# A change to a kernel

A Trainium2 kernel in raw Bass. Each change is traced through the code before it is run; then its result is given, and at the end why.

## The inputs

From the reference program:

~~~python
kernel_name = 'mk_metaformer_d1_conv_nchw256_r4_e692e5'
~~~

The reference program's inputs, by name, type and shape:

~~~text
x: float32 [16, 64, 32, 32]
L0_conv_w1: float32 [64, 64, 2, 3]
L0_conv_gamma1: float32 [64]
L0_conv_beta1: float32 [64]
L0_conv_mean1: float32 [64]
L0_conv_var1: float32 [64]
L0_conv_w2: float32 [64, 64, 2, 3]
L0_conv_gamma2: float32 [64]
L0_conv_beta2: float32 [64]
L0_conv_mean2: float32 [64]
L0_conv_var2: float32 [64]
L0_ffn_gate_w: float32 [64, 16]
L0_ffn_gate_b: float32 [16]
L0_ffn_w1: float32 [16, 64, 128]
L0_ffn_w2: float32 [16, 64, 128]
L0_ffn_w3: float32 [16, 128, 64]
~~~

## The kernel

This version passes the check below. Parts that the changes do not touch are left out, as marked.

~~~python
from contextlib import ExitStack
import concourse.bass as bass
from concourse import mybir
ALU = mybir.AluOpType
ACT = mybir.ActivationFunctionType
AX = mybir.AxisListType
F32 = mybir.dt.float32
F32R = mybir.dt.float32r
BF16 = mybir.dt.bfloat16
F16 = mybir.dt.float16
U32 = mybir.dt.uint32
I32 = mybir.dt.int32
P = 128
# ... lines 14 to 29 left out
AT_WEIGHT, AT_TOKEN, ROW = 64, 68, 72
NOWHERE = 1 << 20
def metaformer_kernel(nc, x, w1, gamma1, beta1, mean1, var1, w2, gamma2, beta2, mean2, var2,
                      gate_w, gate_b, ffn_w1, ffn_w2, ffn_w3, out):
    B, C, H, W = x.shape
    E, D, HID = ffn_w1.shape
    _, _, KH, KW = w1.shape
    HW = H * W
    PAIRS = B // 2
# ... lines 39 to 42 left out
    TILES = 2 * CH * TPC
# ... lines 44 to 47 left out
    STRIDE = 2 * D
    PAYLOADS = 4
    LOADS = 8
# ... lines 51 to 56 left out
    assert C == D == 64 and 2 * C == P and HID == P and CH == 2 and E == 16 and TILES == 16
# ... lines 58 to 60 left out
    results = nc.dram_tensor("results", [TOKENS, D], F32, kind="Internal").ap()
    with ExitStack() as ctx:
# ... lines 63 to 66 left out
        def sem(name):
            return ctx.enter_context(nc.semaphore(name))
# ... lines 69 to 104 left out
        up_raw = sb("up_raw", [P, 2, E, HID], F32)
        up_w = sb("up_w", [P, E, 2, HID], F32R)
        down_raw = sb("down_raw", [P, E, D], F32)
        down_w = sb("down_w", [P, E, STRIDE], F16)
        blank = up_w[:, :, :, :].rearrange("p e m h -> p (e m h)").bitcast(F32)[:, 0:37 * ROW]
# ... lines 110 to 114 left out
        scales = sb("scales", [P, 2], F32)
# ... lines 116 to 166 left out
        no_row = sb("no_row", [P, LINES], F32)
        some_row = sb("some_row", [P, LINES], F32)
        lower = sb("lower", [P, LINES, LINES], F32)
        lower_count = sb("lower_count", [P, LINES], F32)
        full_before = sb("full_before", [P, LINES], F32)
        open_count = sb("open_count", [P, 1], F32)
        seat_shift = sb("seat_shift", [P, 2], F32)
        seat_full = sb("seat_full", [P, 2], F32)
        passed = sb("passed", [P, 2, LINES], F32)
        passed_count = sb("passed_count", [P, 2], F32)
        page_at = sb("page_at", [P, 2], F32)
        meets = sb("meets", [P, 2, LINES], F32)
        open_at = sb("open_at", [P, 2], F32)
        is_open = sb("is_open", [P, 2], F32)
        order = sb("order", [2, P], I32)
        on_page = sb("on_page", [P, 2, LINES], F32)
        expert_on_page = sb("expert_on_page", [P, 2, PER_LINE, LINES], F32)
        roster_f = sb("roster_f", [P, 2, PER_LINE], F32)
        roster = sb("roster", [P, 2, PER_LINE], I32)
        all_one = sb("all_one", [P, LINES], F32)
        offset = sb("offset", [P, LINES], F32)
        base = sb("base", [P, LINES], F32)
        back = sb("back", [P, LINES], F32)
        base_old = sb("base_old", [P, LINES], F32)
        page_in = [sb(f"page_in{i}", [P, BY, D + ROW], F32) for i in range(LOADS)]
        xs_hi = [sb(f"xs_hi{i}", [P, CW], F32R) for i in range(2)]
        xs_lo = [sb(f"xs_lo{i}", [P, CW], F32R) for i in range(2)]
        act_s = [xc[:, i * CW:(i + 1) * CW] for i in range(2)]
        scaled = [sq[:, CW:HW], branch1[:, CW:HW]]
        hidden = [sb(f"hidden{i}", [P, CW], F32) for i in range(2)] + [sq[:, 0:CW]]
        late = branch1[:, 0:CW].bitcast(F16)
        hidden_hi = [sb(f"hidden_hi{i}", [P, CW], F16) for i in range(2)] + [late[:, 0:CW]]
        hidden_lo = [sb(f"hidden_lo{i}", [P, CW], F16) for i in range(2)] + [late[:, CW:2 * CW]]
        low_sum = [sb(f"low_sum{i}", [P, BY, D], F32) for i in range(2)]
        result = [sb(f"result{i}", [P, BY, D], F32) for i in range(LOADS)]
        result_in = [a[:, :].rearrange("p (t d) -> p t d", d=D) for a in (*x_in, x_ln, bn_sum)]
        out_sb = [up_raw[:, i // 2, 8 * (i % 2):8 * (i % 2) + 8, :].rearrange("p e h -> p (e h)") for i in range(OUTS)]
        up = [bank(f"up{i}", 2 * CW) for i in range(2)]
        turn = [bank(f"turn{i}") for i in range(2)]
        small = bank("small")
        lines = bank("lines")
        cen = [up[0][:, c * CW:(c + 1) * CW] for c in range(CH)]
        cv = [up[1][:, c * CW:(c + 1) * CW] for c in range(CH)]
        var_ps = [small[:, n * TILES:(n + 1) * TILES] for n in range(2)]
        gate_ps = small[:, 32:32 + TILES * E]
        largest_ps = small[:, 32 + TILES * E:CW]
        chosen_ps = lines[:, (TILES + 1) * LINES:(TILES + 1) * LINES + P].bitcast(BF16)
        count_ps = lines[:, 0:TILES * LINES].rearrange("p (t l) -> p t l", l=LINES)
        rank_ps = lines[:, 0:(TILES + 1) * LINES].rearrange("p (t l) -> p t l", l=LINES)
        table_link = sem("table_link")
        bn_in, gate_in, conv_in, down_in = sem("bn_in"), sem("gate_in"), sem("conv_in"), sem("down_in")
        up_in = [sem(f"up_in{m}") for m in range(2)]
        x_loaded = [sem(f"x_loaded{i}") for i in range(2)]
        blanked = sem("blanked")
# ... lines 221 to 226 stand in the diff
        var_ready, var_read, rstd_ready = sem("var_ready"), sem("var_read"), sem("rstd_ready")
        log_made = [sem(f"log_made{n}") for n in range(2)]
        guessed = [sem(f"guessed{n}") for n in range(2)]
        refined = [sem(f"refined{n}") for n in range(2)]
        weights_placed = sem("weights_placed")
        widened, norm_ready, x_ln_ready = sem("widened"), sem("norm_ready"), sem("x_ln_ready")
        conv1_ready, relu1_ready, conv1_read = sem("conv1_ready"), sem("relu1_ready"), sem("conv1_read")
        conv2_ready, conv2_read, relu_ready, x2_ready = sem("conv2_ready"), sem("conv2_read"), sem("relu_ready"), sem("x2_ready")
        centered2, squared2, copied2 = sem("centered2"), sem("squared2"), sem("copied2")
        var2_ready, var2_read, rstd2_ready = sem("var2_ready"), sem("var2_read"), sem("rstd2_ready")
        turned_ready, channels_ready = sem("turned_ready"), sem("channels_ready")
        gate_ready, gate_read, route_link = sem("gate_ready"), sem("gate_read"), sem("route_link")
        gap_ready, gap_done = sem("gap_ready"), sem("gap_done")
        chosen_ready, chosen_turned, chosen_read = sem("chosen_ready"), sem("chosen_turned"), sem("chosen_read")
        counts_ready, hot_ready, ranks_ready, slots_ready = sem("counts_ready"), sem("hot_ready"), sem("ranks_ready"), sem("slots_ready")
        scattered = [sem(f"scattered{i}") for i in range(PAYLOADS)]
        page_loaded = [sem(f"page_loaded{i}") for i in range(LOADS)]
        rows_turned, xs_hi_ready, xs_ready = sem("rows_turned"), sem("xs_hi_ready"), sem("xs_ready")
        up_ready, silu_done, hidden_done = sem("up_ready"), sem("silu_done"), sem("hidden_done")
        scaled_done = sem("scaled_done")
        hidden_turned, hi_done, lo_done = sem("hidden_turned"), sem("hi_done"), sem("lo_done")
        down_done, low_read, result_ready = sem("down_done"), sem("low_read"), sem("result_ready")
        returned = [sem(f"returned{i}") for i in range(LOADS)]
        result_loaded = [sem(f"result_loaded{q}") for q in range(PAIRS)]
        last_loaded = [sem(f"last_loaded{c}") for c in range(CH)]
        back_ready, back_read = sem("back_ready"), sem("back_read")
        stored = [sem(f"stored{i}") for i in range(OUTS)]
        PM_IDENT, PM_MEAN, PM_GATE, PM_TABLES, PM_BN = 3, 8, 11, 18, 19
        DM_CENTER, DM_ZEROS, DM_TWICE, DM_EPS, DM_ALL = 5, 8, 10, 12, 15
        WM_LARGEST, WM_SCALES = 4, 10
        block = ctx.enter_context(nc.Block())
        def cols(c):
            return slice(c * CW, (c + 1) * CW)
        def pages_of(g):
            return min(BY, PAGES - BY * g)
        def groups_of_pair(q):
            ahead = LINES if q < KNOWN - 1 else 0
            return min(GROUPS, -(-(TILES * (q + 1) + LINES - 1 + ahead) // BY))
        EARLY = PAIRS - 3
        back_step = {TILES * q + 74 + 2 * c: (q, c) for q in range(EARLY) for c in range(CH)}
        last_down = {BY * g + pages_of(g) + LAG: g for g in range(GROUPS)}
        @block.sync
        def _(sp):
            def load(q):
                if q >= 2:
                    sp.wait_ge(x2_ready, CH * (q - 1))
                sp.dma_start(x_in[q % 2][:, :], x_pairs[q]).then_inc(x_loaded[q % 2], 16)
            load(0)
            sp.dma_start(conv_raw[0:C, :], w1.rearrange("o c i j -> o (c i j)")).then_inc(conv_in, 16)
            sp.dma_start(conv_raw[C:P, :], w2.rearrange("o c i j -> o (c i j)")).then_inc(conv_in, 16)
            for i, v in enumerate((gamma1, beta1, mean1, var1, gamma2, beta2, mean2, var2)):
                sp.dma_start(bn_rows[i:i + 1, :], v.rearrange("(one c) -> one c", one=1)).then_inc(bn_in, 16)
            sp.wait_ge(pool_made, PM_GATE)
            for half in range(2):
                sp.dma_start(gate_mat[half * D:(half + 1) * D, half, :], gate_w).then_inc(gate_in, 16)
            sp.dma_start(gate_bias[:, :], gate_b.partition_broadcast(P)).then_inc(gate_in, 16)
            load(1)
            for m, w in enumerate((ffn_w1, ffn_w2)):
                for half in range(2):
                    sp.dma_start(up_raw[half * D:(half + 1) * D, m, :, :],
                                 w.rearrange("e d h -> d e h")).then_inc(up_in[m], 16)
            sp.dma_start(down_raw[:, :, :], ffn_w3.rearrange("e h d -> h e d")).then_inc(down_in, 16)
# ... lines 289 to 300 left out
            for i in range(PAYLOADS):
                sp.wait_ge(scattered[i], 16 * TILES * len(range(i, KNOWN, PAYLOADS)))
            for g in range(GROUPS):
# ... lines 304 to 306 left out
                if g == SOON // BY:
                    for i in range(PAYLOADS):
                        sp.wait_ge(scattered[i], 16 * TILES * len(range(i, PAIRS, PAYLOADS)))
# ... lines 310 to 314 left out
                for k, row in enumerate(starts):
                    at = pages[bass.ds(row, P), :]
                    sp.dma_start(page_in[g % LOADS][:, k, D:D + ROW], at).then_inc(page_loaded[g % LOADS], 16)
                    sp.dma_start(page_in[g % LOADS][:, k, 0:D], at[:, 0:D]).then_inc(page_loaded[g % LOADS], 16)
# ... lines 319 to 332 left out
                    result_store(q)
            for q in range(EARLY, PAIRS - 1):
                all_returned(groups_of_pair(q))
                result_load(q)
            sp.wait_ge(back_ready, CH * (PAIRS - 4))
            all_returned(GROUPS)
            for c in range(CH):
                half = slice(c * TILES // 2, (c + 1) * TILES // 2)
                sp.dma_start(result_in[(PAIRS - 1) % 4][:, half, :], result_rows(PAIRS - 1)[:, half, :])\
                    .then_inc(last_loaded[c], 16)
            for i in range(OUTS):
                sp.wait_ge(stored[i], sum(16 if q < EARLY else 16 * CH for q in range(i, PAIRS, OUTS)))
        @block.gpsimd
        def _(pool):
            pool.memset(ident[:, :], 0.0).then_inc(pool_made, 1)
            pool.memset(mean_mat[:, :], 0.0).then_inc(pool_made, 1)
            pool.wait_ge(pool_made, 2)
            pool.affine_select(out=ident[:, :], in_=ident[:, :], compare_op=ALU.not_equal, fill=1.0,
                               base=0, pattern=[[-1, P]], channel_multiplier=1).then_inc(pool_made, 1)
            for half in range(2):
                pool.wait_ge(pool_made, PM_IDENT + half)
                pool.memset(mean_mat[half * C:(half + 1) * C, half * C:(half + 1) * C], 1.0 / C)\
                    .then_inc(pool_made, 1)
            pool.wait_ge(pool_made, 5)
            pool.memset(mean_col[:, :], 0.0).then_inc(pool_made, 1)
            pool.memset(minus_half[:, :], -0.5).then_inc(pool_made, 1)
            pool.wait_ge(pool_made, 7)
            pool.memset(mean_col[0:C, 0:1], 1.0 / C).then_inc(pool_made, 1)
            pool.wait_ge(pool_made, 8)
            pool.memset(mean_col[C:P, 1:2], 1.0 / C).then_inc(pool_made, 1)
            pool.wait_ge(pool_made, 9)
            pool.memset(gate_mat[:, :, :], 0.0).then_inc(pool_made, 1)
            pool.iota(rank_int[:, :], [[-1, E]], base=E, channel_multiplier=0).then_inc(pool_made, 1)
            pool.wait_ge(pool_made, PM_GATE)
            pool.iota(place_int[:, :], [[0, 1]], base=0, channel_multiplier=1).then_inc(pool_made, 1)
            pool.iota(counted[:, :], [[1, 8]], base=0, channel_multiplier=0).then_inc(pool_made, 1)
            pool.iota(token_int[:, :], [[1, TILES]], base=0, channel_multiplier=TILES).then_inc(pool_made, 1)
            pool.memset(upper[:, :], 1.0).then_inc(pool_made, 1)
            pool.wait_ge(pool_made, 15)
            pool.affine_select(out=upper[:, :], in_=upper[:, :], compare_op=ALU.is_gt, fill=0.0,
                               base=0, pattern=[[1, P]], channel_multiplier=-1).then_inc(pool_made, 1)
            pool.iota(line_int[:, :], [[1, LINES]], base=1, channel_multiplier=0).then_inc(pool_made, 1)
            pool.iota(page_row_int[:, :], [[P * P, 2]], base=0, channel_multiplier=P).then_inc(pool_made, 1)
            pool.wait_ge(dve_made, DM_EPS)
            pool.tensor_tensor(bn_tmp[:, :, 0:1], bn_tmp[:, :, 0:1],
                               minus_half[:, 0:2].unsqueeze(2), ALU.pow).then_inc(pool_made, 1)
            for j in range(PER_LINE):
                for l in range(LINES):
                    pool.memset(expert_of[:, j, l:l + 1], float(expert_on(l, j) * STRIDE)).then_inc(experts_set, 1)
            pool.wait_ge(blanked, 64)
            def scatter(q):
                pool.wait_ge(channels_ready, CH * (q + 1))
                pool.wait_ge(slots_ready, q + 1)
                for t in range(TILES):
                    pool.indirect_dma_start(
# ... lines 388 to 395 stand in the diff
                    pool.wait_ge(result_ready, g + 1)
                elif g < GROUPS - 3:
                    pool.wait_ge(silu_done, min(PAGES, BY * (g + 2) + k + 1))
                pool.indirect_dma_start(
                    out=results, out_offset=bass.IndirectOffsetOnAxis(
                        ap=page_in[g % LOADS][:, k, D + AT_TOKEN:D + AT_TOKEN + 1].bitcast(U32), axis=0),
                    in_=result[g % LOADS][:, k, :], in_offset=None,
                    bounds_check=TOKENS - 1, oob_is_err=False).then_inc(returned[g % LOADS], 16)
        @block.scalar
        def _(act):
            act.preload_act_table_set("natural_log_exp_and_others")
            act.wait_ge(dve_made, 1)
            act.activation(warm[:, 1:2], warm[:, 0:1], ACT.Copy).then_inc(signed, 1)
            act.wait_ge(conv_in, 32)
            for half in range(2):
                act.activation(conv_sign[:, :, half, :],
                               conv_raw[:, :].rearrange("p (c t) -> p t c", t=len(TAPS)), ACT.Sign)\
                    .then_inc(taps_signed, 1)
            act.wait_ge(tables_made, 2)
            for part in range(4):
                act.dma_start(pages.rearrange("(p part r) w -> part p r w", p=P, part=4)[part], blank)\
                    .then_inc(blanked, 16)
            def sign(c, q):
                act.wait_ge(centered, CH * q + c + 1)
                if q and c == 0:
                    act.wait_ge(conv1_ready, CH * q)
                act.activation(sign1[:, c * ROWS:(c + 1) * ROWS, 1:W + 1],
                               cen[c].rearrange("p (h w) -> p h w", w=W), ACT.Sign).then_inc(signed, 1)
            def square(c, q):
                if q == 1 and c == 0:
                    act.wait_ge(var_ready, 1)
                if q >= 2 and c == 0:
                    act.wait_ge(var2_ready, q - 1)
                act.activation(sq[:, cols(c)], cen[c], ACT.Square).then_inc(squared, 1)
            def copy(c, q):
                if q and c == 0:
                    act.wait_ge(x_ln_ready, CH * q)
                act.activation(xc[:, cols(c)], cen[c], ACT.Copy).then_inc(copied, 1)
            def root(n, q):
                if n == 1:
                    act.preload_act_table_set("natural_log_exp_and_others")
                act.wait_ge((var_ready, var2_ready)[n], q + 1)
                if q:
                    act.wait_ge((rstd_ready, rstd2_ready)[n], q)
                act.activation(log_var[:, n, :], var_ps[n], ACT.Ln, bias=both_eps[:, n:n + 1]).then_inc(log_made[n], 1)
                act.wait_ge(log_made[n], q + 1)
                act.activation(guess[:, n, :], log_var[:, n, :], ACT.Exp, scale=-0.5).then_inc(guessed[n], 1)
            def wide(c, q):
                act.wait_ge(rstd_ready, q + 1)
                if q:
                    act.wait_ge(norm_ready, CH * (q - 1) + c + 1)
                half = TILES // 2
                act.activation(rstd_wide[:, c * half:(c + 1) * half, :],
                               rstd[:, 0, c * half:(c + 1) * half].unsqueeze(2).to_broadcast([P, half, C]), ACT.Copy)\
                    .then_inc(widened, 1)
            def conv1(c, q):
                act.wait_ge(conv1_ready, CH * q + c + 1)
                act.activation(branch1[:, cols(c)], cv[c], ACT.Relu, scale=bn[:, 0, 0:1], bias=bn[:, 0, 1:2])\
                    .then_inc(relu1_ready, 1)
                act.wait_ge(relu1_ready, CH * q + c + 1)
                if q and c == 0:
                    act.wait_ge(conv2_ready, CH * q)
                act.activation(sign2[:, c * ROWS:(c + 1) * ROWS, 1:W + 1],
                               branch1[:, cols(c)].rearrange("p (h w) -> p h w", w=W), ACT.Sign)\
                    .then_inc(conv1_read, 1)
            def relu(c, q):
                act.wait_ge(conv2_read, CH * q + c + 1)
                act.activation(bn_sum[:, cols(c)], bn_sum[:, cols(c)], ACT.Relu, bias=bn[:, 1, 1:2])\
                    .then_inc(relu_ready, 1)
            def square2(c, q):
                act.wait_ge(centered2, CH * q + c + 1)
                if c == 0:
                    act.wait_ge(var_ready, min(q + 2, PAIRS))
                    if q == PAIRS - 1:
                        act.wait_ge(var2_ready, q)
                act.activation(sq[:, cols(c)], cen[c], ACT.Square).then_inc(squared2, 1)
            def copy2(c, q):
                if q and c == 0:
                    act.wait_ge(gate_ready, q)
                act.activation(xc2[:, cols(c)], cen[c], ACT.Copy).then_inc(copied2, 1)
            def gap_tangent(q):
                act.wait_ge(gap_ready, q + 1)
                if q:
                    act.wait_ge(weights_placed, q)
                act.activation(gap_tanh[:, :], gap[:, :], ACT.Tanh, scale=0.5).then_inc(gap_done, 1)
            def chosen_copy(q):
                act.wait_ge(chosen_turned, q + 1)
                if q:
                    act.wait_ge(counts_ready, q)
                act.activation(chosen_t[:, :, :].rearrange("p a n -> p (a n)"), chosen_ps, ACT.Square)\
                    .then_inc(chosen_read, 1)
            def make_hi(m):
                if m == 0:
                    act.wait_ge(blanked, 64)
                    act.wait_ge(up_in[0], 32)
                else:
                    act.wait_ge(weights_made, WM_SCALES)
# ... lines 493 to 503 stand in the diff
                if 0 <= b < PAIRS:
                    for c in range(CH):
                        square2(c, b)
                    for c in range(CH):
                        copy2(c, b)
                if t == 1:
                    act.wait_ge(dve_made, DM_ALL)
                if 0 <= s < PAIRS:
                    for c in range(CH):
                        conv1(c, s)
                if 0 <= b < PAIRS:
                    root(1, b)
                if a < PAIRS:
                    for c in range(CH):
                        sign(c, a)
                    for c in range(CH):
                        square(c, a)
                    for c in range(CH):
                        copy(c, a)
                if t == 3:
                    make_hi(2)
                if r >= 0:
                    chosen_copy(r)
                if 0 <= s < PAIRS:
                    for c in range(CH):
                        relu(c, s)
                if a < PAIRS:
                    root(0, a)
                    for c in range(CH):
                        wide(c, a)
                if r >= 0:
                    gap_tangent(r)
                if t == 1:
                    make_hi(0)
                if t == 3:
                    make_hi(1)
            def rows_high(g):
                act.wait_ge(rows_turned, g + 1)
                if g >= 2:
                    act.wait_ge(up_ready, BY * (g - 1))
                width = pages_of(g) * P
                act.activation(xs_hi[g % 2][:, 0:width], small[:, 0:width], ACT.Copy).then_inc(xs_hi_ready, 1)
            def silu(n):
                act.wait_ge(up_ready, n + 1)
                if n >= 2:
                    act.wait_ge(hidden_done, n - 1)
                gates = up[n % 2][:, :].rearrange("p (j m h) -> p j m h", j=PER_LINE, m=2)[:, :, 0, :]
                act.activation(act_s[n % 2].rearrange("p (j h) -> p j h", j=PER_LINE), gates, ACT.Silu)\
                    .then_inc(silu_done, 1)
                g, k = n // BY, n % BY
                for j in range(SCALED):
                    last = act.activation(scaled[n % 2][:, j * HID:(j + 1) * HID],
                                          up[n % 2][:, (2 * j + 1) * HID:(2 * j + 2) * HID], ACT.Copy,
                                          scale=page_in[g % LOADS][:, k, D + AT_WEIGHT + j:D + AT_WEIGHT + j + 1])
                last.then_inc(scaled_done, 1)
            def hidden_high(n):
# ... lines 560 to 562 left out
                act.activation(hidden_hi[n % 3][:, :], turn[n % 2][:, :], ACT.Copy).then_inc(hi_done, 1)
            def low_copy(g):
# ... lines 565 to 569 left out
                act.activation(low_sum[g % 2][:, 0:n, :], both[:, 0:n, 1, :], ACT.Copy).then_inc(low_read, 1)
# ... lines 571 to 585 left out
        def _(pe):
# ... lines 587 to 754 left out
            def turn_rows(g):
# ... lines 756 to 758 left out
                for k in range(pages_of(g)):
                    last = pe.transpose(small[:, k * P:(k + 1) * P], page_in[g % LOADS][:, k, 0:2 * D], ident[:, :])
# ... lines 761 to 767 left out
            def up_product(n, experts):
# ... lines 769 to 773 left out
                weights = up_w[:, :, :, :].rearrange("p e m h -> p (e m h)")
# ... lines 775 to 793 left out
            def down_product(n, experts):
# ... lines 795 to 799 left out
                weights = down_w[:, :, :].rearrange("p e w -> p (e w)")
                at = k * 2 * D
                for j, e in enumerate(experts):
                    pe.matmul(lines[:, at:at + 2 * D], hidden_hi[n % 3][:, j * P:(j + 1) * P],
                              weights[:, bass.ds(e, 2 * D)], start=(j == 0), stop=False, skip_group_check=True)
                    last = pe.matmul(lines[:, at:at + D], hidden_lo[n % 3][:, j * P:(j + 1) * P],
                                     weights[:, bass.ds(e, D)], start=False, stop=(j == PER_LINE - 1),
# ... lines 807 to 817 left out
            pe.wait_ge(lo_made, 3)
# ... lines 819 to 841 left out
        def _(dve):
# ... lines 843 to 848 left out
            dve.tensor_tensor(center_mat[:, :], ident[:, :], mean_mat[:, :], ALU.subtract).then_inc(dve_made, 1)
# ... lines 850 to 856 left out
            def batch_norms(part):
# ... lines 858 to 873 left out
                dve.tensor_tensor(bn[:, :, 1:2], raw[:, :, 1:2], bn_tmp[:, :, 1:2], ALU.subtract).then_inc(dve_made, 1)
# ... lines 875 to 916 left out
                dve.tensor_scalar(place[:, 1:2], place[:, 4:5], 2.0, 3.0, ALU.is_equal, ALU.mult)
                dve.tensor_scalar(place[:, 2:3], place[:, 4:5], 3.0, None, ALU.is_equal).then_inc(tables_made, 1)
                dve.wait_ge(tables_made, 8)
                dve.tensor_reduce(place[:, 3:4], place[:, 0:3], AX.X, ALU.add).then_inc(tables_made, 1)
                dve.wait_ge(tables_made, 9)
                dve.tensor_copy(place_bits[:, 6:7], place[:, 3:4]).then_inc(tables_made, 1)
                dve.wait_ge(tables_made, 10)
            def more_tables():
                link = table_link
                y, one, two = place_bits[:, 0:1], place_bits[:, 4:5], place_bits[:, 6:7]
                dve.tensor_tensor(place_bits[:, 1:2], y, one, ALU.bitwise_xor)
                dve.tensor_tensor(place_bits[:, 2:3], y, two, ALU.bitwise_xor).then_inc(link, 1)
                dve.wait_ge(link, 1)
                dve.tensor_tensor(place_bits[:, 3:4], place_bits[:, 2:3], one, ALU.bitwise_xor).then_inc(link, 1)
                dve.wait_ge(link, 2)
                dve.tensor_copy(place[:, 0:4], place_bits[:, 0:4]).then_inc(link, 1)
                dve.wait_ge(link, 3)
                dve.tensor_tensor(on_line[:, 0:16].rearrange("p (s c) -> p s c", c=4),
                                  place[:, 0:4].unsqueeze(2).to_broadcast([P, 4, 4]),
                                  counted_f[:, 0:4].unsqueeze(1).to_broadcast([P, 4, 4]), ALU.is_equal)
                dve.tensor_tensor(on_line[:, 16:20], place[:, 4:5].to_broadcast([P, 4]), counted_f[:, 0:4],
                                  ALU.is_equal)
                dve.tensor_tensor(on_tile[:, :], place[:, 5:6].to_broadcast([P, 8]), counted_f[:, :],
                                  ALU.is_equal).then_inc(link, 1)
                dve.wait_ge(link, 4)
                dve.tensor_tensor(incident[:, :, :], on_tile[:, :].unsqueeze(2).to_broadcast([P, 8, LINES]),
                                  on_line[:, :].unsqueeze(1).to_broadcast([P, 8, LINES]), ALU.mult)\
                    .then_inc(tables_made, 2)
            def find_largest(m):
                if m < 2:
                    dve.wait_ge(up_in[m], 32)
                    source = up_raw[:, m, :, :].rearrange("p e h -> p (e h)")
                else:
                    dve.wait_ge(down_in, 16)
                    source = down_raw[:, :, :].rearrange("p e d -> p (e d)")
                dve.tensor_reduce(largest[:, m:m + 1], source, AX.X, ALU.max, apply_absolute_value=True)\
                    .then_inc(weights_made, 1)
            def spread_largest():
                dve.wait_ge(reduced, 1)
                dve.tensor_reduce(largest_of[:, :], largest_ps[0:3, 0:P], AX.X, ALU.max).then_inc(spread_ready, 1)
                dve.wait_ge(spread_ready, 1)
                dve.tensor_scalar(largest_on[:, :], ident[0:3, 0:3], largest_of[:, 0:1], None, ALU.mult)\
                    .then_inc(spread_ready, 1)
            def scale_weights():
                def then(ins, count):
                    ins.then_inc(weights_made, 1)
                    dve.wait_ge(weights_made, count)
                dve.wait_ge(reduced, 2)
                then(dve.tensor_scalar(largest[:, :], largest_ps[:, P:P + 3], LEAST_WEIGHT, None, ALU.max), 5)
                then(dve.tensor_tensor(largest[:, 1:2], largest[:, 0:1], largest[:, 1:2], ALU.mult), 6)
                then(dve.reciprocal(scales[:, :], largest[:, 1:3]), 7)
                then(dve.tensor_scalar(scales[:, 0:1], scales[:, 0:1], 2.0 ** 14 / D ** 2, None, ALU.mult), 8)
                then(dve.tensor_scalar(scales[:, 1:2], scales[:, 1:2], 2.0 ** 14, None, ALU.mult), 9)
                then(dve.tensor_scalar(scales[:, :].bitcast(U32), scales[:, :].bitcast(U32), EXPONENT_BITS, None,
                                       ALU.bitwise_and), 10)
# ... lines 972 to 989 stand in the diff
                links += 1
                ins.then_inc(route_link, 1)
            def settled(back=0):
                dve.wait_ge(route_link, links - back)
            def spread(a, n):
                return a.unsqueeze(2).to_broadcast([P, TILES, n])
            def x_norm(c, q):
                dve.wait_ge(norm_ready, CH * q + c + 1)
                dve.wait_ge(copied, CH * q + c + 1)
                dve.tensor_tensor(x_ln[:, cols(c)], turn[c][:, :], xc[:, cols(c)], ALU.mult).then_inc(x_ln_ready, 1)
            def conv2(c, q):
                dve.wait_ge(conv2_ready, CH * q + c + 1)
                dve.wait_ge(x_ln_ready, CH * q + c + 1)
                dve.scalar_tensor_tensor(out=bn_sum[:, cols(c)], in0=cv[c], scalar=bn[:, 1, 0:1],
                                         in1=x_ln[:, cols(c)], op0=ALU.mult, op1=ALU.add).then_inc(conv2_read, 1)
            def residual(c, q):
                dve.wait_ge(relu_ready, CH * q + c + 1)
                dve.tensor_tensor(x2[:, q, cols(c)], x_in[q % 2][:, cols(c)], bn_sum[:, cols(c)], ALU.add)\
                    .then_inc(x2_ready, 1)
            def newton(n, q):
                dve.wait_ge(guessed[n], q + 1)
                if n == 0 and q:
                    dve.wait_ge(widened, CH * q)
                eps = (EPS_CONV_LN, EPS_TOKEN_LN)[n]
                dve.scalar_tensor_tensor(out=slack[:, n, :], in0=guess[:, n, :], scalar=-0.5, in1=guess[:, n, :],
                                         op0=ALU.mult, op1=ALU.mult).then_inc(refined[n], 1)
                dve.wait_ge(refined[n], q + 1)
                dve.scalar_tensor_tensor(out=slack[:, n, :], in0=var_ps[n], scalar=eps, in1=slack[:, n, :],
                                         op0=ALU.add, op1=ALU.mult).then_inc((var_read, var2_read)[n], 1)
                dve.wait_ge((var_read, var2_read)[n], q + 1)
                dve.scalar_tensor_tensor(out=rstd[:, n, :], in0=slack[:, n, :], scalar=1.5, in1=guess[:, n, :],
                                         op0=ALU.add, op1=ALU.mult).then_inc((rstd_ready, rstd2_ready)[n], 1)
            def channels(c, q):
                dve.wait_ge(turned_ready, CH * q + c + 1)
                dve.wait_ge(rstd2_ready, q + 1)
                if c == 0 and q >= PAYLOADS:
                    dve.wait_ge(scattered[q % PAYLOADS], 16 * TILES * (q // PAYLOADS))
                half = slice(c * TILES // 2, (c + 1) * TILES // 2)
                dve.tensor_tensor(payload[q % PAYLOADS][:, half, 0:C],
                                  turn[c][:, :].rearrange("p (t d) -> p t d", d=C),
                                  rstd[:, 1, half].unsqueeze(2).to_broadcast([P, TILES // 2, C]), ALU.mult)\
                    .then_inc(channels_ready, 1)
            def ranks():
                return first_rank[:, :].unsqueeze(1).to_broadcast([P, TILES, E])
            def top_one(n, pick):
                then(dve.tensor_reduce(best[:, n, :], logits[:, :, :], AX.X, ALU.max))
                if n == 1:
                    settled()
                    dve.tensor_tensor(gap[:, :], best[:, 0, :], best[:, 1, :], ALU.subtract).then_inc(gap_ready, 1)
                settled()
                then(dve.tensor_tensor(match[:, :, :], logits[:, :, :], spread(best[:, n, :], E), ALU.is_equal))
                settled()
                then(dve.tensor_tensor(key[:, :, :], match[:, :, :], ranks(), ALU.mult))
                settled()
# ... lines 1044 to 1060 left out
            def second_choice(q):
# ... lines 1062 to 1065 left out
                dve.tensor_tensor(chosen[:, :, :], pick1[:, :, :], pick2[:, :, :], ALU.subtract).then_inc(chosen_ready, 1)
# ... lines 1067 to 1076 left out
            def line_parts(q):
# ... lines 1078 to 1082 left out
                if q >= PAYLOADS:
                    dve.wait_ge(scattered[q % PAYLOADS], 16 * TILES * (q // PAYLOADS))
# ... lines 1085 to 1093 left out
            def paging(q):
# ... lines 1095 to 1101 left out
                then(dve.tensor_tensor(full[:, :], filled_int[:, :], left_int[:, :], ALU.subtract))
                then(dve.tensor_scalar(now[:, :], left_int[:, :], 0.0, None, ALU.is_gt))
                settled()
                then(dve.tensor_tensor(added[:, :], now[:, :], was[:, :], ALU.subtract))
# ... lines 1106 to 1120 left out
                then(dve.tensor_tensor(back[:, :], base[:, :], offset[:, :], ALU.subtract))
# ... lines 1122 to 1130 left out
            def slots(q):
# ... lines 1132 to 1146 left out
                if q >= PAYLOADS:
                    dve.wait_ge(scattered[q % PAYLOADS], 16 * TILES * (q // PAYLOADS))
                settled()
                dve.tensor_copy(slot_int[q % PAYLOADS][:, :], slot[:, :]).then_inc(slots_ready, 1)
            def order_pages():
# ... lines 1152 to 1179 left out
                then(dve.tensor_tensor(seat_full[:, :], page_row[:, :], seat_shift[:, :], ALU.subtract))
# ... lines 1181 to 1220 left out
                                             on_page[:, h, :].unsqueeze(1).to_broadcast([P, PER_LINE, LINES]),
                                             expert_of[:, :, :], ALU.mult)
                step(last, 6)
                step(dve.tensor_reduce(roster_f[:, :, :], expert_on_page[:, :, :, :], AX.X, ALU.add), 7)
                step(dve.tensor_copy(roster[:, :, :], roster_f[:, :, :]), 8)
            def rows_low(g):
                width = pages_of(g) * P
                dve.wait_ge(xs_hi_ready, g + 1)
                dve.tensor_tensor(xs_lo[g % 2][:, 0:width], small[:, 0:width], xs_hi[g % 2][:, 0:width].bitcast(F32),
                                  ALU.subtract).then_inc(xs_ready, 1)
            batch_norms(0)
            place_taps()
            batch_norms(1)
            batch_norms(2)
            for t in range(PAIRS + 4):
                a, s, b, r, z = t, t - 1, t - 2, t - 3, t - 4
                if z >= 0:
                    weights(z)
                    paging(z)
                    if z == KNOWN - 1:
                        at_base = links
                    slots(z)
                if 0 <= r < PAIRS:
                    first_choice()
                if t == PAIRS + 2:
                    order_rows()
                if t == 3:
                    spread_largest()
                    scale_weights()
                if 0 <= b < PAIRS:
                    newton(1, b)
                if 0 <= r < PAIRS:
                    second_choice(r)
                if 0 <= b < PAIRS:
                    for c in range(CH):
                        channels(c, b)
                    if t == 2:
                        find_largest(1)
                        find_largest(2)
                    score(b)
                if 0 <= r < PAIRS:
                    places(r)
                if 0 <= s < PAIRS:
                    for c in range(CH):
                        conv2(c, s)
                    for c in range(CH):
                        residual(c, s)
                if a < PAIRS:
                    newton(0, a)
                if 0 <= r < PAIRS:
                    find_line(r)
                    line_parts(r)
                if a < PAIRS:
                    for c in range(CH):
# ... lines 1275 to 1284 stand in the diff
                if z == KNOWN - 1:
                    order_pages()
            rows_low(0)
            make_roster()
            def hide(n):
                g, k = n // BY, n % BY
                if n >= 3:
                    dve.wait_ge(hidden_turned, n - 2)
                values = up[n % 2][:, :].rearrange("p (j m h) -> p j m h", j=PER_LINE, m=2)[:, :, 1, :]
                dve.wait_ge(silu_done, n + 1)
                for j in range(SCALED, PER_LINE):
                    at = slice(j * HID, (j + 1) * HID)
                    dve.scalar_tensor_tensor(
                        out=hidden[n % 3][:, at], in0=values[:, j, :],
                        scalar=page_in[g % LOADS][:, k, D + AT_WEIGHT + j:D + AT_WEIGHT + j + 1],
                        in1=act_s[n % 2][:, at], op0=ALU.mult, op1=ALU.mult)
                dve.wait_ge(scaled_done, n + 1)
                dve.tensor_tensor(hidden[n % 3][:, 0:SCALED * HID], scaled[n % 2][:, 0:SCALED * HID],
                                  act_s[n % 2][:, 0:SCALED * HID], ALU.mult).then_inc(hidden_done, 1)
            def hidden_low(n):
                dve.wait_ge(hi_done, n + 1)
                dve.tensor_tensor(hidden_lo[n % 3][:, :], turn[n % 2][:, :], hidden_hi[n % 3][:, :], ALU.subtract)\
                    .then_inc(lo_done, 1)
            def add_halves(g):
                n = pages_of(g)
                dve.wait_ge(low_read, g + 1)
                if g >= LOADS:
                    dve.wait_ge(returned[g % LOADS], 16 * BY * (g // LOADS))
                both = lines[:, :].rearrange("p (n a d) -> p n a d", n=BY, a=2)
                dve.tensor_tensor(result[g % LOADS][:, 0:n, :], both[:, 0:n, 0, :], low_sum[g % 2][:, 0:n, :],
                                  ALU.add).then_inc(result_ready, 1)
            def add_input(c, q, source):
                dve.wait_ge(back_ready, CH * q + c + 1)
                if c == 0 and q >= OUTS:
                    dve.wait_ge(stored[q % OUTS], 16 * (q // OUTS))
                dve.scalar_tensor_tensor(out=out_sb[q % OUTS][:, cols(c)], in0=source, scalar=unscale[:, 1:2],
                                         in1=x2[:, q, cols(c)], op0=ALU.mult, op1=ALU.add).then_inc(back_read, 1)
            for n in range(PAGES + LAG + 1):
                if n in last_down:
                    add_halves(last_down[n])
                if 0 <= n - 3 < PAGES:
                    hidden_low(n - 3)
                if n < PAGES:
                    hide(n)
                if n in back_step:
                    q, c = back_step[n]
                    add_input(c, q, turn[(n - 1) % 2][:, :])
                if n % BY == 2 and n // BY + 1 < GROUPS:
                    rows_low(n // BY + 1)
            for q in range(EARLY, PAIRS):
                for c in range(CH):
                    add_input(c, q, up[q % 2][:, cols(c)])
_INS = ["x", "L0_conv_w1", "L0_conv_gamma1", "L0_conv_beta1", "L0_conv_mean1", "L0_conv_var1",
        "L0_conv_w2", "L0_conv_gamma2", "L0_conv_beta2", "L0_conv_mean2", "L0_conv_var2",
        "L0_ffn_gate_w", "L0_ffn_gate_b", "L0_ffn_w1", "L0_ffn_w2", "L0_ffn_w3"]
# ... lines 1340 to 1355 left out
~~~

## The check

Each version is built for the chip and then run in the instruction-level simulator with its race detector on. The run must end, and the outputs must be finite and agree with the reference within bounds. A version can fail by a data race, a semaphore race, a deadlock, NaN or inf, wrong values, a read of memory that it has not written, or a refusal by the build. The simulator fills memory that was never written with NaN and refuses most reads of bytes that still belong to an earlier tile. The race detector takes semaphore waits and drains, with what follows from them, as order. Queue order serves between TensorE's matmuls and transposes, except in the row-tile case below; on another engine it does not order a compute instruction's write after an earlier compute instruction's read, whatever the distance. It also counts as data races, when nothing orders them, two engines on one PSUM bank and 32-partition quadrant, reads included; two matmuls from different row tiles of one tiling mode into one bank and quadrant; and two Pool instructions in which different Q7 cores both read or both write the same 16 partitions, the cores being counted from each operand's start partition. A wait on an engine's compute instruction covers its earlier compute instructions. Most reads of SBUF or PSUM bytes last written under another tensor's name are refused, padding included.

## Change 1, to the kernel above

~~~diff
--- before.py
+++ after.py
@@ -221,6 +221,7 @@
         pool_made, dve_made, tables_made = sem("pool_made"), sem("dve_made"), sem("tables_made")
         taps_signed, taps_turned, bn_turned = sem("taps_signed"), sem("taps_turned"), sem("bn_turned")
         weights_made, hi_made, lo_made, reduced = sem("weights_made"), sem("hi_made"), sem("lo_made"), sem("reduced")
+        raw_scaled = sem("raw_scaled")
         spread_ready, roster_made, experts_set = sem("spread_ready"), sem("roster_made"), sem("experts_set")
         order_link, order_turned, order_made = sem("order_link"), sem("order_turned"), sem("order_made")
         centered, signed, squared, copied = sem("centered"), sem("signed"), sem("squared"), sem("copied")
@@ -388,8 +389,19 @@
                         out=pages, out_offset=bass.IndirectOffsetOnAxis(ap=slot_int[q % PAYLOADS][:, t:t + 1], axis=0),
                         in_=payload[q % PAYLOADS][:, t, :], in_offset=None)\
                         .then_inc(scattered[q % PAYLOADS], 16)
+            def make_low(m):
+                pool.wait_ge(hi_made, (1, 3, 2)[m])
+                if m == 1:
+                    pool.tensor_tensor(up_w[D:P, :, 1, :], up_raw[D:P, 1, :, :], up_w[D:P, :, 1, :].bitcast(F32),
+                                       ALU.subtract).then_inc(lo_made, 1)
+                else:
+                    pool.tensor_tensor(down_w[:, :, D:2 * D], down_raw[:, :, :], down_w[:, :, 0:D], ALU.subtract)\
+                        .then_inc(lo_made, 1)
             for q in range(PAIRS):
                 scatter(q)
+                if q == 0:
+                    make_low(2)
+                    make_low(1)
             for n in range(PAGES):
                 g, k = n // BY, n % BY
                 if k == 0:
@@ -493,11 +505,15 @@
                 if m == 0:
                     act.activation(up_w[:, :, 0, :], up_raw[:, 0, :, :], ACT.Copy).then_inc(hi_made, 1)
                 elif m == 1:
-                    act.activation(up_w[:, :, 1, :], up_raw[:, 1, :, :], ACT.Copy, scale=scales[:, 0:1])\
-                        .then_inc(hi_made, 1)
+                    act.activation(up_raw[:, 1, :, :], up_raw[:, 1, :, :], ACT.Copy, scale=scales[:, 0:1])\
+                        .then_inc(raw_scaled, 1)
+                    act.wait_ge(raw_scaled, 2)
+                    act.activation(up_w[:, :, 1, :], up_raw[:, 1, :, :], ACT.Copy).then_inc(hi_made, 1)
                 else:
-                    act.activation(down_w[:, :, 0:D], down_raw[:, :, :], ACT.Copy, scale=scales[:, 1:2])\
-                        .then_inc(hi_made, 1)
+                    act.activation(down_raw[:, :, :], down_raw[:, :, :], ACT.Copy, scale=scales[:, 1:2])\
+                        .then_inc(raw_scaled, 1)
+                    act.wait_ge(raw_scaled, 1)
+                    act.activation(down_w[:, :, 0:D], down_raw[:, :, :], ACT.Copy).then_inc(hi_made, 1)
             act.wait_ge(dve_made, DM_ZEROS)
             for t in range(PAIRS + 3):
                 a, s, b, r = t, t - 1, t - 2, t - 3
@@ -972,18 +988,10 @@
                 then(dve.scalar_tensor_tensor(out=unscale[:, 0:1], in0=scales[:, 0:1], scalar=2.0, in1=scales[:, 1:2],
                                               op0=ALU.mult, op1=ALU.mult), 11)
                 dve.reciprocal(unscale[:, 1:2], unscale[:, 0:1]).then_inc(weights_made, 1)
-            def make_low(m):
-                dve.wait_ge(hi_made, (1, 3, 2)[m])
-                if m == 0:
-                    dve.tensor_tensor(up_w[D:P, :, 0, :], up_raw[D:P, 0, :, :], up_w[D:P, :, 0, :].bitcast(F32),
-                                      ALU.subtract).then_inc(lo_made, 1)
-                elif m == 1:
-                    dve.scalar_tensor_tensor(out=up_w[D:P, :, 1, :], in0=up_raw[D:P, 1, :, :], scalar=scales[D:P, 0:1],
-                                             in1=up_w[D:P, :, 1, :].bitcast(F32), op0=ALU.mult, op1=ALU.subtract)\
-                        .then_inc(lo_made, 1)
-                else:
-                    dve.scalar_tensor_tensor(out=down_w[:, :, D:2 * D], in0=down_raw[:, :, :], scalar=scales[:, 1:2],
-                                             in1=down_w[:, :, 0:D], op0=ALU.mult, op1=ALU.subtract).then_inc(lo_made, 1)
+            def make_low_gate():
+                dve.wait_ge(hi_made, 1)
+                dve.tensor_tensor(up_w[D:P, :, 0, :], up_raw[D:P, 0, :, :], up_w[D:P, :, 0, :].bitcast(F32),
+                                  ALU.subtract).then_inc(lo_made, 1)
             links = 0
             def then(ins):
                 nonlocal links
@@ -1275,10 +1283,7 @@
                         x_norm(c, a)
                 if t == 1:
                     find_largest(0)
-                    make_low(0)
-                if t == PAIRS + 1:
-                    make_low(2)
-                    make_low(1)
+                    make_low_gate()
                 if t == 0:
                     make_tables()
                     more_tables()
~~~

### Trace

1. The hunks in order.
 - Semaphores: a new `raw_scaled`.
 - Pool: new `make_low(m)` on `up_w`, `up_raw`, `down_w`, `down_raw`, waiting on `hi_made` and raising `lo_made`. It is called as `make_low(2)`, `make_low(1)` after `scatter(0)`.
 - ScalarE: in `make_hi`, cases 1 and 2 first scale `up_raw[:, 1]` or `down_raw` in place and raise `raw_scaled`, then copy into `up_w` or `down_w`.
 - VectorE: `make_low` becomes `make_low_gate`, which keeps only case 0.
 - VectorE loop: the `t == 1` call is renamed and the `t == PAIRS + 1` block is removed.

2. `raw_scaled` counts. At `t == 3` ScalarE runs `make_hi(2)` before `make_hi(1)`. Case 2 raises it to 1 and waits for 1; case 1 raises it to 2 and waits for 2. Could either wait be met by the wrong increment? Both increments come from one engine in that order, and the wait for 1 precedes the second increment. Each copy therefore reads finished data.

3. The in-place write against earlier readers. `find_largest(1)` and `find_largest(2)` on VectorE read `up_raw[:, 1]` and `down_raw` at `t == 2`, raising `weights_made`. Both scaled cases of `make_hi` run `act.wait_ge(weights_made, WM_SCALES)`, which is 10, and the tenth increment is the mask on `scales` that follows the reductions and their use. ScalarE's writes are ordered after those reads. Each activation's output and input are the same elements, at the same addresses and dtype. Who wrote the bytes first? The DMAs did, and `find_largest` waited on `up_in[1]` and `down_in`, so the order passes on through `weights_made`.

4. The arithmetic. Before, the low part was raw times scale minus high, in one operation. Now the product is stored as fp32 and the subtraction follows. `scales` is masked by `EXPONENT_BITS`, by name leaving a power of two, so the product loses nothing in ordinary range. `unscale` reads `scales` and not the raw weights. No value change appears.

5. Operand legality on Pool. All the operands are SBUF tensors; none is in PSUM. For case 1 the three operands start at partition 64; for case 2 all start at 0. fp32 inputs with an F32R output, and fp32 with F16 into F16, are ordinary elementwise forms. The Trainium skill's SBUF page asks element-size alignment and dim 0 for partitions, which both slices keep.

6. `hi_made` and `lo_made`. ScalarE raises `hi_made` to 1 at `t == 1`, to 2 in `make_hi(2)`, to 3 in `make_hi(1)`. The tuple `(1, 3, 2)[m]` gives 2 for Pool's case 2 and 3 for case 1, which match. `lo_made` now comes from VectorE once and Pool twice. The printed reader is `pe.wait_ge(lo_made, 3)`, which needs all three, so no partial mix can satisfy it.

7. Deadlock. Pool reaches `make_low` after `scatter(0)`, which needs `slots_ready` 1 from VectorE at `t == 4`. ScalarE's `make_hi(2)` and `make_hi(1)` at `t == 3` wait only on `weights_made` and their own `raw_scaled`. Nothing printed there waits on a later scatter or on `lo_made`. With VectorE no longer waiting on `hi_made` 3, no cycle appears.

8. Later writes to `up_raw`. `out_sb` lies over `up_raw` and VectorE writes it in `add_input`. Pool's read of `up_raw[D:P, 1]` now precedes a write on another engine. `add_input` waits `back_ready`, and TensorE's product stage stands behind `lo_made` 3. The lines that raise `back_ready` are left out, but the printed loop runs it long after that stage has begun. The suspicion is weak.

9. Pool's neighbours. Are the two new Pool instructions ordered with each other? `make_low(2)` covers 128 partitions from 0: core 4 has 64 to 79, core 5 has 80 to 95, core 6 has 96 to 111, core 7 has 112 to 127. `make_low(1)` uses `[D:P]`, which starts at 64, so by the check's counting core 0 has 64 to 79, core 1 has 80 to 95, core 2 has 96 to 111, core 3 has 112 to 127. On partitions 64 to 127 different cores both read (`down_raw`, then `up_raw`) and both write (`down_w`, then `up_w`).

10. The wait between them is only `pool.wait_ge(hi_made, 3)`. That increment comes from ScalarE's `make_hi(1)`, which waits on `weights_made` and `raw_scaled`, never on `lo_made`. It says nothing about Pool's `make_low(2)`. The Trainium skill's GPSIMD page states that consecutive Pool instructions are no barrier between the Q7 cores and that a completion semaphore wait is needed. Pool issue order therefore does not close the pair.

11. Does the rule need the same bytes? The check names the same 16 partitions, not the same tensor. The setup code agrees: after `mean_col[C:P, 1:2]`, which starts at 64, it runs `pool.wait_ge(pool_made, 9)` before the memset of `gate_mat`, a different tensor of full height. Likewise `pool_made` 5 is awaited between the offset `mean_mat` memset and the full `mean_col` memset. `make_low(1)` has no such wait on the instruction before it.

12. Another neighbour: the `expert_of` memsets on Pool, apparently full height though the allocation line is left out, raise `experts_set`, and no printed Pool wait on that semaphore stands before `make_low(1)`. That may be a second pair of the same kind. It adds to the finding but is not needed.

13. Weighing. The semaphore counts, values and in-place scaling close. The unordered pair `make_low(2)` and `make_low(1)`, on partitions 64 to 127 through different cores, is present on every schedule, since only `hi_made` separates them. The forecast is a data race report on Pool.

Verdict before the run: it fails with a data race (chance of passing: 8 in 100).

### Result

The version failed with a data race.

~~~text
RaceCondition: Serialization hazard (Pool instruction with Q7 core 4 reading SBUF partitions 64-79 then Pool instruction with Q7 core 0 reading SBUF partitions 64-79): the earlier instruction completes at semaphore $171 >= 256 and engine Pool has only waited for $171 >= 0 when the current instruction issues; two Q7 cores both reading, or both writing, the same 16 SBUF partitions at the same time can corrupt data and hang the Pool engine (seen on trn2 hardware). Make the Pool engine wait for the earlier instruction's completion before it issues the current one.
Earlier instruction:
I-1558 :  PL DMACopy out=[dt.float32@pages_set:[[72, 18944], [1, 72]]] in=[dt.float32@payload0_set+1080:[[1152, 128], [1, 72]], dt.uint32@slot_int0_set+15:[[16, 128], [1, 1]], R[Pool_last_index_1556]] queue=qPoolDynamic mode=Copy oob_is_err=True cce_op=AluOpType.bypass single_packet=False ant_dge_precooked=False  update:S[scattered0]+=16
Current instruction:
I-1562 :  PL TensorTensor wait:S[hi_made]>=3 out=[dt.float32r@up_w_set+262272:[[4096, 64], [256, 16], [1, 128]]] in=[dt.float32@up_raw_set+264192:[[4096, 64], [1, 2048]], dt.float32@up_w_set+262272:[[4096, 64], [256, 16], [1, 128]]] op=AluOpType.subtract  update:S[lo_made]++1
~~~

## Trying a fix

The earlier instruction is the last DMA of `scatter(0)`, with core 4 reading partitions 64-79. The current one is `make_low(1)`, whose `[D:P]` operands start at 64, so core 0 reads them. `$171` belongs to `scattered0`; 256 is 16 times `TILES` 16, and Pool has waited for 0. The call placed after `scatter(0)` set this off, a pair that steps 9 and 10 missed. A repair must drain that scatter first. The same slip lies between `make_low(2)` and `make_low(1)`, and between `make_low(1)` and the DMAs of `scatter(1)`. `lo_made` 2 closes the former, covering the `expert_of` memsets too; `lo_made` 3 closes the latter. Waits at the call keep the work on Pool and the offset slices.

~~~diff
--- before.py
+++ after.py
@@ -402,5 +402,8 @@
                 if q == 0:
                     make_low(2)
+                    pool.wait_ge(scattered[0], 16 * TILES)
+                    pool.wait_ge(lo_made, 2)
                     make_low(1)
+                    pool.wait_ge(lo_made, 3)
             for n in range(PAGES):
                 g, k = n // BY, n % BY
~~~

Both sides of `make_low(1)` are now closed: all sixteen DMAs of `scatter(0)` and `make_low(2)` finish before it, and it finishes before `scatter(1)`. Count 2 of `lo_made` needs `make_low_gate` and `make_low(2)`, since the third increment follows the wait. VectorE raises its one at `t == 1`, before the slots of pair 0, so no cycle appears. What remains is a fault in values or left-out lines that the first report hid. Chance of passing: 86 in 100.

The patched version passed the check.

The pass confirms that the three waits suffice in the simulator; the patched version was not run on a chip. It tests neither the `lo_made` 2 nor the `lo_made` 3 wait alone. This cures the fault: `make_low(1)` loses its overlap with the scatters on both sides and with `make_low(2)`. "must drain that scatter first" is too strong: calling it before `scatter(0)`, with its own waits, is an untested alternative.

## Why change 1 failed

Two different Q7 cores must not both read, or both write, the same 16 partitions unordered. The check states this rule and the message repeats it; the GPSIMD page agrees that consecutive Pool instructions are no barrier. Before the change `make_low` ran on VectorE, so no Pool instruction there started at partition 64. The hazard is real on trn2.

The trace in hindsight. The forecast was right, by the right rule but a different pair. Steps 9 and 10 decided it, and they hold: the pair they found is real by the printed code but was not reported. Steps 9 to 12 missed the scatters on either side.

The patched version orders the trace's pair as well. Step 12's memsets, with their allocation left out, remain unreported; the wait for `lo_made` 2 covers them as earlier Pool instructions. Step 8 rested on left-out lines. The passing run leaves its weak suspicion unsupported.

To carry over. When elementwise work moves onto Pool, compare it with the earlier and later Pool instructions, indirect DMAs included, whose operands start at another partition. Where different Q7 cores would both read, or both write, the same 16 partitions, the later instruction needs a wait or an explicit drain before it that shows the earlier one complete.
